# A change to a kernel

A Trainium2 kernel in raw Bass. Each change is traced through the code before it is run; then its result is given, and at the end why.

## The kernel

This version passes the check below. Parts that the changes do not touch are left out, as marked.

~~~python
from contextlib import ExitStack
import concourse.bass as bass
from concourse import mybir
F32 = mybir.dt.float32
I32 = mybir.dt.int32
F16 = mybir.dt.float16
ALU = mybir.AluOpType
ACT = mybir.ActivationFunctionType
AX = mybir.AxisListType
def gnn_kernel(nc, a, out):
    N, D = a["x"].shape
    E = a["src"].shape[0]
    NW, WN = 20, 125
    GT, TE = 5, 128
    GE = GT * TE
    NG = E // GE
    RING = 5
    CHUNK = 5
    NCH = NG // CHUNK
    WF = WN + 2
    assert NW * WN == N and NG * GE == E and NG % RING == 0 and NG <= 128
    R = a["L2_gnn_weight"].shape[0]
    H, HD = a["L3_gnn_a_src"].shape
    DH = D + H
# ... lines 25 to 27 left out
    NC, CN = 5, N // 5
    EPS = 1e-5
# ... lines 30 to 36 stand in the diff
    MM_STEPS = {0: 1, 2: R // 2, 3: 1}
    with ExitStack() as ctx:
        def sb(name, shape, dt=F32):
            return ctx.enter_context(nc.sbuf_tensor(name, shape, dt))
        def sem(name):
            return ctx.enter_context(nc.semaphore(name))
        h_table = nc.dram_tensor("h_table", (N, D), F32, kind="Internal").ap()
        xt_table = nc.dram_tensor("xt_table", (N * R, D), F32, kind="Internal").ap()
# ... lines 45 to 50 left out
        hh_table = nc.dram_tensor("hh_table", (N, DH), F32, kind="Internal").ap()
# ... lines 52 to 61 left out
        block_words = sb("block_words", [1, NBLK], I32)
        block_base = sb("block_base", [128, NBLK])
        stage = sb("stage", [128, 2 * CHUNK * GT * DH])
        rows_att = stage[:].rearrange("p (r j c) -> p r j c", r=2 * CHUNK, j=GT)
        rows = stage[:, 0:RING * GT * DH].rearrange("p (r j c) -> p r j c", r=RING, j=GT)
        attr = stage[:, RING * GT * DH:RING * GT * (DH + D)].rearrange("p (r j c) -> p r j c", r=RING, j=GT)
# ... lines 68 to 74 stand in the diff
        src_f = sb("src_f", [128, NG, GT])
        lanes = sb("lanes", [128, WF])
# ... lines 77 to 83 left out
        diag = scratch[:, 2 * GE + GT * DH:2 * GE + GT * DH + H * TE].rearrange("p (h e) -> p h e", h=H)
# ... lines 85 to 87 left out
        pieces = stage[0:NG, 0:2 * DH].rearrange("p (t c) -> p t c", t=2)
        piece_sel = stage[0:NG, CHUNK * GT * DH:CHUNK * GT * DH + 2 * N].rearrange("p (t n) -> p t n", t=2)
# ... lines 90 to 109 left out
        onehot = [sb("onehot", [128, GT, WF])[:],
# ... lines 111 to 138 left out
        bank = [psum[:, 512 * i:512 * i + 512] for i in range(8)]
# ... lines 140 to 145 left out
        raw = stage[0:NG, 0:3 * GE].bitcast(I32).rearrange("p (a e) -> p a e", a=3)
        flt = stage[0:NG, 3 * GE:7 * GE].rearrange("p (a e) -> p a e", a=4)
        starts_g = stage[0:NG, 7 * GE:8 * GE + 1]
        span_f = sb("span_f", [NG, 6])
        bounds = sb("bounds", [128, NW + RING + 1])
# ... lines 151 to 153 left out
        key_g, lane_g = stage[0:NG, 0:GE], pos_g
        in_w, order_w, kept_order = (inside, above), (order, stage[0:NG, GE:2 * GE]), stage[0:NG, 2 * GE:3 * GE]
        iotas = scratch[:, 7 * GE:7 * GE + (NG * GT + 1 + TE) // 2].bitcast(F16)
        tile_iota, lane_iota = iotas[:, 0:NG * GT], iotas[:, NG * GT + 1:NG * GT + 1 + TE]
        zeros = sb("zeros", [128, 320])
        place_of_group = sb("place_of_group", [NG, 2])
        before = sb("before", [128, 128])
        before_w = sb("before_w", [NG, NW])
        share = sb("share", [NG, NW])
        offset = sb("offset", [128, NW])
        base = sb("base", [NG, NW + RING])
# ... lines 165 to 175 stand in the diff
        TURN = GT * 320 + GT * TE
        turn_t = [scratch[:, TURN * q:TURN * q + GT * 320].bitcast(F16).rearrange("p (j t) -> p j t", j=GT) for q in range(2)]
        turn_p = [scratch[:, TURN * q + GT * 320:TURN * q + TURN].bitcast(F16).rearrange("p (j k e) -> p j k e", j=GT, k=2) for q in range(2)]
        s_edges, s_x, s_w, s_const = sem("edges_loaded"), sem("x_loaded"), sem("weights_loaded"), sem("constants_ready")
        s_flt, s_lists_t, s_lists = sem("lists_float"), sem("lists_transposed"), sem("lists_ready")
# ... lines 181 to 184 left out
        s_table = sem("table_written")
        s_x_new = {l: sem(f"x_new{l}") for l in (2, 3)}
# ... lines 187 to 193 stand in the diff
        s_sum = {l: sem(f"group_summed{l}") for l in (1, 2, 3)}
        s_mm_tiles, s_tile_t, s_tiles, s_keys, s_words = (sem(n) for n in ("tile_ranges", "tile_table_written", "tile_ranges_spread",
                                                                           "keys_ready", "block_ranges_ready"))
        s_hot, s_used, s_block, s_kept, s_agg = (sem(n) for n in ("hot_ready", "hot_used", "block_counted", "counts_kept", "window_aggregated"))
# ... lines 198 to 208 left out
        s_srcc = sem("s_src_compact")
        s_half = [sem(f"half_gathered{p}") for p in range(2)]
# ... lines 211 to 215 left out
        s_first, s_more, s_split, s_part = sem("group_summed_first"), sem("window_summed_more"), sem("pieces_split"), [sem(f"piece_written{b}") for b in range(CHUNK)]
# ... lines 217 to 221 left out
        s_gp, s_sd, s_fin, s_ob, s_obt = sem("graph_sums"), sem("std_wanted"), sem("affine_ready"), sem("out_staged"), sem("out_transposed")
        s_sdr = sem("std_done")
# ... lines 224 to 230 stand in the diff
            return v.rearrange("(a d) -> a d", a=1).broadcast_to([n, v.shape[0]])
        def pairs(eng, step):
            for b in range(2):
                step(0, b, True)
            with eng.Fori(1, NW // 2) as i:
                for b in range(2):
                    step(i, b, False)
        def rings(eng, step, lo=0, hi=NG // RING):
            with eng.Fori(lo, hi) as i:
                for b in range(RING):
                    step(i, b)
        def decoded(eng, word):
            why = "the list holds windows of nodes"
            first = nc.s_assert_within(eng.snap(word & 31), 0, NW - 1, skip_runtime_bounds_check_because=why)
            end = nc.s_assert_within(eng.snap((word >> 5) & 31), 1, NW, skip_runtime_bounds_check_because=why)
            return first, end
        def word_of(eng, g, by=0):
            return eng.value_load(spans[0:1, by, bass.ds(g, 1)], min_val=0, max_val=32 * NW + NW - 1)
        def window_word(eng, g, by=0):
            return decoded(eng, word_of(eng, g, by))
        class Words:
            def __init__(self, eng):
                self.eng = eng
                self.regs = [[eng.alloc_register(f"word_{nc.next_id()}") for _ in range(2)] for _ in range(2)]
# ... lines 255 to 264 left out
        def visits_of(eng, first_end, first_visit, further_visit):
            first, end = first_end
# ... lines 267 to 272 left out
        def each_window(eng, g, first_visit, further_visit, by=0):
            visits_of(eng, window_word(eng, g, by), first_visit, further_visit)
        def chunks(eng, step):
            with eng.Fori(0, NCH // 2) as i:
                for p in range(2):
                    step(2 * i + p, i, p, False)
            step(NCH - 1, NCH // 2, 0, True)
# ... lines 280 to 296 left out
        def tiles_of_block(eng, block):
# ... lines 298 to 300 left out
            end = nc.s_assert_within(eng.snap(word >> 10), 1, NG * GT, skip_runtime_bounds_check_because=why)
# ... lines 302 to 319 left out
        def moved_in_two(eng, out_, in_, signal):
            for lo, hi in SPREAD:
                eng.dma_start(out_[lo:hi], in_[lo:hi]).then_inc(signal, 16)
        block = ctx.enter_context(nc.Block())
        @block.sync
        def _(sp):
# ... lines 326 to 340 left out
            sp.wait_ge(s_flt, 2)
# ... lines 342 to 368 left out
            with sp.Fori(0, NG // RING - 1) as i:
                for b in range(RING):
                    sp.wait_ge(s_add, RING * i + b + 1)
# ... lines 372 to 392 left out
        def _(pool):
# ... lines 394 to 415 left out
            nc.gpsimd.affine_select(out=ident[:], in_=ident[:], compare_op=ALU.not_equal, fill=1.0, base=0,
                                    pattern=[[-1, 128]], channel_multiplier=1).then_inc(s_const, 1)
# ... lines 418 to 433 left out
            for w in range(NW):
                nc.gpsimd.tensor_scalar(in_w[w % 2], win_g, float(w), None, ALU.is_equal).then_inc(s_inside, 1)
# ... lines 436 to 439 left out
            pool.sem_inc(s_share, 1)
            pool.wait_ge(s_spread_p, 1)
            nc.gpsimd.tensor_scalar(base[:, 0:NW], base[:, 0:NW], -1.0, None, ALU.add)
            pool.drain()
            nc.gpsimd.tensor_tensor(base[:, 0:NW], base[:, 0:NW], offset[0:NG, :], ALU.add)
            pool.drain()
            for w in range(NW):
                nc.gpsimd.tensor_scalar(in_w[w % 2], win_g, float(w), base[:, w:w + 1], ALU.is_equal, ALU.mult)
# ... lines 448 to 489 stand in the diff
                nc.scalar.activation(rstd[:], rstd[:], ACT.Sqrt).then_inc(s_std, 1)
                act.wait_ge(s_rstd, l + 1)
                with act.Fori(0, NW) as w:
                    nc.scalar.activation(out_(w), window(x, w), ACT.Relu,
                                         bias=shift[:, bass.ds(w, 1)], scale=rstd[:, bass.ds(w, 1)]).then_inc(s_h[l], 1)
            def turned(l, blocks):
                def step(i, b, first):
                    act.wait_ge(s_nt, NT_BASE[l] + 2 * i + b + 1)
                    if not first:
                        act.wait_ge(s_mm, MM_BASE[l] + MM_STEPS[l] * (2 * i + b - 1))
                    nc.scalar.activation(nodesT_b[:, b, 0:blocks * WN], bank[b][:, 0:blocks * WN], ACT.Copy
                                         ).then_inc(s_ntc, 1)
                pairs(act, step)
            normed(0, lambda w: acc[:, bass.ds(w, 1), 0:D].rearrange("p w d -> p (w d)"))
            def keep_counts(w, b, k):
                block = PER_WINDOW * w + k
                act.wait_ge(s_block, block + 1)
                nc.scalar.activation(counts[:, b, :, BN * k:BN * k + BN],
                                     bank[4 + (b + k) % 2][0:WN, 0:KEYS].rearrange("p (n a) -> p a n", a=NW), ACT.Copy).then_inc(s_kept, 1)
# ... lines 509 to 518 left out
            def keep_prefix():
                act.wait_ge(s_prefix, 1)
                nc.scalar.activation(base[:, 0:NW], bank[7][0:NG, 300:300 + NW], ACT.Copy)
                nc.scalar.activation(offset[:], bank[7][:, 300 + NW:300 + 2 * NW], ACT.Copy).then_inc(s_spread_p, 1)
# ... lines 523 to 528 left out
            def relu_rows(i, b):
                act.wait_ge(s_add, RING * i + b + 1)
                nc.scalar.activation(rows[:, b, :, 0:D], rows[:, b, :, 0:D], ACT.Relu).then_inc(s_relu, 1)
            def relu_and_scale(i, b):
                relu_rows(i, b)
                g = RING * i + b
                act.wait_ge(s_lane, g + 1)
                for j in range(GT):
                    low, high = (moves[:, k, bass.ds(g, 1), j] for k in (2, 3))
# ... lines 538 to 540 left out
                last.then_inc(s_turn, 1)
# ... lines 542 to 581 left out
            def attention_unsorted():
                visits = Visits(act)
                def visit(w):
                    v = visits.next()
                    act.wait_ge(s_oht, v)
                    nc.scalar.activation(onehot_t[:, 0:4 * TE], bank[0][0:WN, :], ACT.Copy)
                    nc.scalar.activation(onehot_t[:, 4 * TE:], bank[1][0:WN, 0:TE], ACT.Copy).then_inc(s_ohtc, 1)
                    act.wait_ge(s_dec, v)
                    nc.scalar.activation(decay[:], decay[:], ACT.Exp).then_inc(s_dexp, 1)
                    act.wait_ge(s_arg, v)
                    nc.scalar.activation(weight[:], score[:], ACT.Exp).then_inc(s_exp, 1)
                with act.Fori(0, NG) as g:
                    each_window(act, g, visit, visit)
            def attention_sorted():
# ... lines 596 to 602 left out
                def select(b, word, loads):
                    act.wait_ge(s_drow[b], 16 * loads)
                    def visit(ahead):
                        def body(w):
                            v = visits.next()
                            act.wait_ge(s_sdst, act.snap(v + 1) if ahead else v)
                            nc.scalar.activation(s_dst_wide[:, b % 2, CH - H:CH], window(s_dst, w), ACT.Copy)
                            nc.scalar.activation(node_sel[:, b % 2, :], dst_rows[:, b, :], ACT.Abs, bias=neg_node[:, bass.ds(w, 1)])
                            act.drain()
                            nc.scalar.activation(node_sel[:, b % 2, :], node_sel[:, b % 2, :], ACT.Relu,
                                                 bias=ones[0:WN, 0:1], scale=-1.0).then_inc(s_sel, 1)
                        return body
                    visits_of(act, word, visit(b == 0), visit(True))
# ... lines 616 to 618 left out
                def scores(c, i, p):
                    act.wait_ge(s_half[p], 16 * GT * CHUNK * (i + 1))
                    nc.scalar.activation(s_src_c[:], rows_att[:, CHUNK * p:CHUNK * p + CHUNK, :, D:DH].rearrange("p b j h -> p j b h"),
# ... lines 622 to 628 left out
                def select_and_load(c, b, p):
                    select(b, words.of(p, b), c + 1)
                    act.wait_ge(s_sel, visits.now())
# ... lines 632 to 638 stand in the diff
                words.load(0, 0)
                for b in range(CHUNK):
                    select_and_load(0, b, 0)
                scores(0, 0, 0)
                def step(c, i, p, tail):
                    act.wait_ge(s_wt, c + 1)
                    nc.scalar.activation(rows_att[:, CHUNK * p:CHUNK * p + CHUNK, :, D:DH].rearrange("p b j h -> p j b h"),
                                         weight_at[p], ACT.Copy).then_inc(s_wc, 1)
                    act.wait_ge(s_split, CHUNK * c + CHUNK)
                    act.sem_inc(s_seen, 1)
                    for b in range(CHUNK):
                        store_piece(c - 1, b)
                    if not tail:
                        for b in range(2, CHUNK):
                            select_and_load(c + 1, b, 1 - p)
                        scores(c + 1, i + p, 1 - p)
                chunks(act, step)
                act.wait_ge(s_pen3, 16 * CHUNK * (NCH + 1))
                act.wait_ge(s_split, NG + CHUNK)
# ... lines 658 to 676 left out
        def _(pe):
            pe.wait_ge(s_const, 1)
            pe.sem_inc(s_nt, 2)
            pe.sem_inc(s_used, KEEP)
            pe.wait_ge(s_keys, 1)
            for i, part in enumerate((key_g, lane_g, flt[:, 0, :], flt[:, 1, :], flt[:, 3, :])):
                if i == 4:
                    pe.wait_ge(s_flt, 2)
# ... lines 685 to 689 left out
            nc.tensor.transpose(bank[7][0:1, 0:NG], span_f[:, 2:3], ident[0:NG, 0:NG]).then_inc(s_lists_t, 1)
            pe.wait_ge(s_words, 1)
            nc.tensor.transpose(bank[7][0:1, 128:128 + NBLK], span_f[0:NBLK, 3:4], ident[0:NBLK, 0:NBLK]).then_inc(s_lists_t, 1)
            def prefix_of_shares():
                pe.wait_ge(s_share, 1)
                pe.wait_ge(s_nb, NB_BASE[0] + NW // 2 - 2)
                nc.tensor.matmul(bank[7][0:NG, 300:300 + NW], before[0:NG, 0:NG], share[:], start=True, stop=True)
                nc.tensor.matmul(bank[7][:, 300 + NW:300 + 2 * NW], ones[0:NG, :], before_w[:], start=True, stop=True).then_inc(s_prefix, 1)
                pe.wait_ge(s_spread_p, 1)
            def turn(l, blocks):
                def step(i, b, first):
                    pe.wait_ge(s_nb, NB_BASE[l] + 2 * i + b + 1)
                    if not first:
                        pe.wait_ge(s_ntc, NTC_BASE[l] + 2 * i + b - 1)
                    for k in range(blocks):
                        last = nc.tensor.transpose(bank[b][:, WN * k:WN * k + WN], nodes_b[:, b, 128 * k:128 * k + 128],
                                                   ident[0:WN, 0:WN])
                    last.then_inc(s_nt, 1)
                return step
            def two_steps(first_step, second_step):
# ... lines 710 to 713 left out
                with pe.Fori(1, NW // 2) as i:
# ... lines 715 to 718 left out
            def sums(l, width, ready, after=lambda i, b: None):
                visits = Visits(pe)
                nc.tensor.matmul(bank[6][0:WN, 0:width], ident[:, 0:WN], zeros[:, 0:width], start=True, stop=True).then_inc(s_sum[l], 1)
# ... lines 722 to 733 stand in the diff
            seen = Visits(pe, GT * NBLK // NW)
            def count_block(w, b, k):
                block = PER_WINDOW * w + k
                out_ = bank[4 + (b + k) % 2][0:WN, :]
# ... lines 738 to 749 stand in the diff
                    pe.wait_ge(s_kept, PER_WINDOW * (v + 1) + 2)
# ... lines 751 to 805 left out
            permute(lambda k: ident[:], lambda o, n: zeros[:, 0:n], True, False).then_inc(s_turned, 1)
            def permute_group(i, b):
                pe.wait_ge(s_turn, RING * i + b + 1)
                for j in range(GT):
                    last = permute(lambda k: turn_p[b % 2][:, j, k, :], lambda o, n: turn_t[b % 2][:, j, o:o + n], False, False)
                last.then_inc(s_turned, 1)
            sums(1, D, lambda i, b: pe.wait_ge(s_relu, RING * i + b + 1), permute_group)
            permute(lambda k: ident[:], lambda o, n: zeros[:, 0:n], False, True).then_inc(s_turned, 1)
            pe.wait_ge(s_perm, 1)
# ... lines 815 to 863 left out
            pe.wait_ge(s_flt, 3)
            nc.tensor.transpose(bank[6][0:1, 0:NG], span_f[:, 2:3], ident[0:NG, 0:NG]).then_inc(s_lists_t, 1)
            pe.wait_ge(s_lists, 2)
            sums(2, D, lambda i, b: pe.wait_ge(s_rows[2][b], 16 * GT * (i + 1)))
# ... lines 868 to 876 left out
            def attention_unsorted():
                visits, tiles = Visits(pe), Visits(pe, GT)
                def group(b, p):
                    def visit(w):
# ... lines 881 to 901 left out
                        last.then_inc(s_sum[3], 1)
# ... lines 903 to 905 left out
            def attention_sorted():
                visits, spreads = Visits(pe), Visits(pe)
                def spread_s_dst(b, word):
                    def visit(first):
                        def body(w):
                            pe.wait_ge(s_sel, spreads.next())
                            for lo, hi in ((0, 512), (512, GE)):
                                last = nc.tensor.matmul(pre[:, lo:hi],
                                                        s_dst_wide[:, b % 2, CH - H - H * b:2 * CH - H - H * b],
                                                        node_sel[:, b % 2, lo:hi], start=first, stop=False)
                            last.then_inc(s_sdst, 1)
                        return body
                    visits_of(pe, word, visit(b == 0), visit(False))
                def sum_group(c, p, b):
                    q = (CHUNK * p + b) % 2
                    def visit(done):
                        def body(w):
                            pe.wait_ge(s_onehot[3], visits.next())
                            for j in range(GT):
                                last = nc.tensor.matmul(bank[5 + q][0:WF, 0:DH], onehot[q][:, j, :], rows_att[:, CHUNK * p + b, j, :],
                                                        start=(j == 0), stop=(j == GT - 1))
                            last.then_inc(done, 1)
                        return body
# ... lines 929 to 938 left out
                pe.sem_inc(s_sdst, 2)
                pe.sem_inc(s_more, 1)
# ... lines 941 to 943 left out
                def step(c, i, p, tail):
                    words.load(c + 1, 1 - p)
                    pe.wait_ge(s_lrelu, c + 1)
                    for k in range(2):
                        spread_s_dst(k, words.of(1 - p, k))
                    pe.wait_ge(s_expc, c + 1)
                    pe.sem_inc(s_seen, 1)
                    for j in range(GT):
                        last = nc.tensor.transpose(weight_bank[p][:, CH * j:CH * j + CH], run[:, TE * j:TE * j + TE], ident[0:CH, 0:CH])
                    last.then_inc(s_wt, 1)
                    for b, spread in enumerate(((2,), (3,), (4,), (), ())):
                        sum_group(c, p, b)
                        if not tail:
                            for k in spread:
                                spread_s_dst(k, words.of(1 - p, k))
                            if 4 in spread:
                                add_s_src(c + 1)
# ... lines 961 to 975 left out
        def _(dve):
            V = nc.vector
            dve.sem_inc(s_nb, 2)
            dve.sem_inc(s_ev, 2)
            ints = lambda t: t.bitcast(I32)
# ... lines 981 to 996 left out
            V.memset(flt[:, 3, GE - 1:GE], 1.0).then_inc(s_flt, 1)
# ... lines 998 to 1009 left out
            V.scalar_tensor_tensor(lane_g, win_g, -float(WN), flt[:, 1, :], ALU.mult, ALU.add).then_inc(s_keys, 1)
# ... lines 1011 to 1023 left out
            def span(windows):
                for q in range(2):
                    V.tensor_scalar(cmp[:, q, :], windows, span_f[:, q:q + 1], None, ALU.is_le)
                dve.drain()
                V.tensor_reduce(rank[:, 0:2], cmp[:], AX.X, ALU.add)
                dve.drain()
                V.tensor_scalar(rank[:, 2:3], rank[:, 1:2], 1.0, 32.0, ALU.add, ALU.mult)
                dve.drain()
                V.tensor_tensor(span_f[:, 2:3], rank[:, 2:3], rank[:, 0:1], ALU.add)
                dve.drain()
# ... lines 1034 to 1046 left out
            V.tensor_copy(span_f[:, 2:3], span_f[:, 2:3]).then_inc(s_flt, 1)
            dve.wait_ge(s_x, 32)
            with dve.Fori(0, NW) as w:
# ... lines 1050 to 1053 left out
            tile_no = tile_iota[0:NBLK, :]
            V.tensor_scalar(low_, tiles_of[:, 0, :], block_edge[:, 1:2], None, ALU.is_le)
            dve.drain()
            V.scalar_tensor_tensor(over, tiles_of[:, 1, :], block_edge[:, 0:1], low_, ALU.is_ge, ALU.mult)
            dve.drain()
            V.scalar_tensor_tensor(high_, tile_no, 1.0, over, ALU.add, ALU.mult)
            V.scalar_tensor_tensor(low_, tile_no, float(NG * GT), over, ALU.subtract, ALU.mult)
# ... lines 1061 to 1066 left out
            V.tensor_scalar(r[:, 3:4], r[:, 1:2], float(NG * GT), None, ALU.add)
            V.tensor_scalar(r[:, 4:5], r[:, 0:1], 1.0, 1024.0, ALU.max, ALU.mult)
            dve.drain()
# ... lines 1070 to 1079 stand in the diff
            V.tensor_copy(block_words[:], bank[7][0:1, 128:128 + NBLK]).then_inc(s_lists, 1)
            dve.drain()
# ... lines 1082 to 1084 left out
            dve.drain()
            for k in range(2):
# ... lines 1087 to 1094 stand in the diff
                                       bounds[:, bass.ds(w, 1)],
                                       lane_of.rearrange("p (j n) -> p j n", j=1).broadcast_to([128, GT, WN]),
                                       ALU.subtract, ALU.is_equal).then_inc(s_onehot[l], 1)
            def onehots_att(g, w, q, nodes, width):
                V.scalar_tensor_tensor(onehot[q][:, :, 0:width],
                                       nodes[:, bass.ds(g, 1), :].rearrange("p g (j n) -> p (g j) n", n=1).broadcast_to([128, GT, width]),
                                       bounds[:, bass.ds(w, 1)],
                                       lane_att[:, 0:width].rearrange("p (j n) -> p j n", j=1).broadcast_to([128, GT, width]),
                                       ALU.subtract, ALU.is_equal).then_inc(s_onehot[3], 1)
# ... lines 1104 to 1106 left out
                return reg
            def held(reg):
# ... lines 1109 to 1117 stand in the diff
                dve.wait_ge(s_zero[l], 1)
                def add_pending(b):
                    w = held(pending)
                    dve.drain()
                    dve.wait_ge(s_sum[l], visits.now())
                    V.tensor_tensor(acc[:, bass.ds(w, 1), 0:width].rearrange("p w d -> p (w d)"),
                                    acc[:, bass.ds(w, 1), 0:width].rearrange("p w d -> p (w d)"),
                                    bank[6 + b % 2][0:WN, 0:width], ALU.add)
                def step(i, b):
                    g = RING * i + b
                    last = ring_before(b)
                    before(i, b)
                    def first_visit(w):
                        visits.next()
                        if last % 2 != b % 2:
                            onehots(g, w, l, b % 2, nodes)
                            add_pending(last)
                        else:
# ... lines 1136 to 1142 stand in the diff
                        onehots(g, w, l, b % 2, nodes)
                        hold(pending, w)
                    each_window(dve, g, first_visit, further_visit, by=int(l == 2))
                    after(i, b)
                rings(dve, step)
                visits.next()
                add_pending(RING - 1)
            made = Visits(dve, GT * NBLK // NW)
# ... lines 1151 to 1164 stand in the diff
                                     ).then_inc(s_scanned, 1)
            def stage0(v, b):
# ... lines 1167 to 1238 left out
            V.tensor_copy(order, ints(above))
            V.tensor_copy(pos_g, ints(inside))
            dve.drain()
            V.tensor_copy(above, ints(rel_g))
            V.tensor_copy(inside, ints(win_g))
# ... lines 1244 to 1248 left out
            for i in range(4):
                for j in range(GT):
                    q = i * GT + j
                    last = V.tensor_copy(moves[:, i, :, j], bank[q // 4][:, 128 * (q % 4):128 * (q % 4) + NG])
            last.then_inc(s_moves, 1)
            def add_attr(i, b):
                dve.wait_ge(s_rows[1][b], 16 * GT * (i + 1))
                dve.wait_ge(s_attr[b], 16 * (i + 1))
                V.tensor_tensor(rows[:, b, :, 0:D], rows[:, b, :, 0:D], attr[:, b, :, :], ALU.add).then_inc(s_add, 1)
            def turn_edges(i, b):
                g = RING * i + b
                dve.wait_ge(s_turned, g if b else g + 1)
                for j in range(GT):
                    lane, tile = (moves[:, k, bass.ds(g, 1), j] for k in range(2))
# ... lines 1263 to 1269 stand in the diff
            for k in range(2):
                V.tensor_copy(flat(moves[:, k, :, :])[:, 0:HALF], bank[2 * k][:, 0:HALF])
                last = V.tensor_copy(flat(moves[:, k, :, :])[:, HALF:], bank[2 * k + 1][:, 0:NG * GT - HALF])
            last.then_inc(s_perm, 1)
            def stage1(i, b, first):
                if not first:
                    dve.wait_ge(s_nt, NT_BASE[1] + 2 * i + b - 1)
                w = 2 * i + b
# ... lines 1278 to 1283 stand in the diff
                    V.bn_stats(st1[:, m, bass.ds(c, 1), :].rearrange("p c s -> p (c s)"), z1T[:, m, bass.ds(CN * c, CN)])
# ... lines 1285 to 1297 left out
            with dve.Fori(0, NC) as c:
# ... lines 1299 to 1360 left out
            def stage_h(l):
                def step(i, b, first):
                    dve.wait_ge(s_h[l], 2 * i + b + 1)
                    if not first:
                        dve.wait_ge(s_nt, NT_BASE[l] + 2 * i + b - 1)
                    V.tensor_copy(nodes_b[:, b, 0:D], window(h, 2 * i + b)).then_inc(s_nb, 1)
                return step
            def take2(i, b, first):
                if not first:
                    dve.wait_ge(s_xt[b], 32 * i)
# ... lines 1371 to 1401 stand in the diff
            dve.drain()
            V.scalar_tensor_tensor(x[:], acc[:, :, 0:D], 0.0, x[:], ALU.max, ALU.add).then_inc(s_x_new[2], 1)
            dve.drain()
            with dve.Fori(0, NW) as w:
                statistics(w, window(x, w))
            norm(3)
            def take3(i, b, first):
# ... lines 1409 to 1419 left out
                                ).then_inc(s_ev, 1)
# ... lines 1421 to 1428 stand in the diff
            def attention_unsorted():
# ... lines 1430 to 1432 left out
                def group(c, p, i):
                    def run_group(b):
                        g = CHUNK * c + b
                        rows_b = rows_att[:, bass.ds(b + CHUNK * p, 1), :, :].rearrange("p r j c -> p (r j) c")
                        def visit(w):
                            v = visits.next()
                            mine = acc[:, bass.ds(w, 1), :].rearrange("p w d -> p (w d)")
                            dve.wait_ge(s_half[p], 16 * GT * CHUNK * (i + 1))
# ... lines 1441 to 1443 left out
                            for j in range(GT):
                                s_src = rows_b[:, j, D:DH].rearrange("p (h e) -> p h e", e=1).broadcast_to([128, H, TE])
                                V.tensor_tensor(diag, ident[:].rearrange("p (h e) -> p h e", h=1).broadcast_to([128, H, TE]), s_src,
# ... lines 1447 to 1449 left out
                                pen = penalty[:, TE * j:TE * j + TE].rearrange("p (h e) -> p h e", h=1).broadcast_to([WN, 4, TE])
# ... lines 1451 to 1489 left out
                            dve.wait_ge(s_sum[3], v)
# ... lines 1491 to 1498 stand in the diff
                        group(c, p, i)(b)
                chunks(dve, step)
            def attention_sorted():
                visits, more, pending = Visits(dve), Visits(dve), [window_register() for _ in range(2)]
                more.next()
                def add_pending(c, b, p, closing):
# ... lines 1505 to 1513 left out
                    dve.wait_ge(s_part[b], stored)
# ... lines 1515 to 1521 stand in the diff
                    n = level_.shape[1]
# ... lines 1523 to 1540 left out
                def group(c, p, b, before):
                    q = (CHUNK * p + b) % 2
                    def first_visit(w):
                        onehots_att(CHUNK * c + b, w, q, dst_k, WF)
                        if b == 0:
                            dve.wait_ge(s_wc, c + 1)
                        mine = rows_att[:, CHUNK * p + b, :, 0:D].rearrange("p j (h d) -> p j h d", h=H)
                        V.tensor_tensor(mine, mine,
                                        weight_at[p][:, :, b, :].rearrange("p j (h e) -> p j h e", e=1).broadcast_to([128, GT, H, HD]),
                                        ALU.mult).then_inc(s_msgc, 1)
                        if before:
                            add_pending(*before, True)
                        hold(pending[q], w)
# ... lines 1554 to 1559 left out
                def step(c, i, p, tail):
                    for b in range(CHUNK):
                        group(c, p, b, (c, b - 1, p) if 0 < b < CHUNK - 1 else None)
                    if not tail:
                        words.load(c + 1, 1 - p)
                        scores(c + 1)
                    add_pending(c, CHUNK - 2, p, True)
                    add_pending(c, CHUNK - 1, p, True)
# ... lines 1568 to 1641 left out
~~~

## The check

Each version is built for the chip and then run in the instruction-level simulator with its race detector on. The run must end, and the outputs must be finite and agree with the reference within bounds. A version can fail by a data race, a semaphore race, a deadlock, NaN or inf, wrong values, a read of memory that it has not written, or a refusal by the build. The simulator fills memory that was never written with NaN and refuses most reads of bytes that still belong to an earlier tile.

## Change 1, to the kernel above

~~~diff
--- before.py
+++ after.py
@@ -30,7 +30,7 @@
     BIG = 1e30
     SLOPE = 0.2
     WEIGHT_LOADS = 20
-    BN, KEEP = 25, 8
+    BN, KEEP = 25, 4
     PER_WINDOW = WN // BN
     NBLK, KEYS = NW * PER_WINDOW, BN * NW
     assert WN % BN == 0 and KEYS <= 512 and N == 2500 and NG * GT < 1024 and NBLK <= 128
@@ -68,7 +68,6 @@
         src_idx = sb("src_idx", [128, NG + 2 * CHUNK, GT], I32)
         rel_idx = sb("rel_idx", [128, NG + RING, GT], I32)
         dst_f = sb("dst_f", [128, NG, GT])
-        slot = sb("slot", [128, 2 * CHUNK, GT], I32)
         spans = sb("spans", [1, 2, NG + CHUNK], I32)
         chunk_spans = sb("chunk_spans", [1, NCH + 1, 2], I32)
         shifted = sb("shifted", [1, NCH + 1, CHUNK], I32)
@@ -165,11 +164,11 @@
         moves = sb("moves", [128, 4, NG, GT])
         moves_flat = moves[:].rearrange("p k g j -> p (k g j)")
         masked = moves_flat[0:WN, 0:H * TE].rearrange("p (h e) -> p h e", h=H)
-        key = src_f[:].rearrange("p g j -> p (g j)")
-        src_lane = moves[:, 0, :, :].rearrange("p g j -> p (g j)")
+        TILES = NG * GT
+        src_lane, key = moves_flat[:, 0:TILES + 1], moves_flat[:, TILES + 1:2 * TILES + 2]
         tiles_of = stage[0:NBLK, 5200:5200 + 2 * NG * GT].rearrange("p (t n) -> p t n", t=2)
-        hot_key = stage[:, 5200:5200 + KEEP * KEYS // 2].bitcast(F16).rearrange("p (r k) -> p r k", r=KEEP)
-        hot_lane = stage[:, 7200:7200 + KEEP * 64].bitcast(F16).rearrange("p (r k) -> p r k", r=KEEP)
+        hot_key = stage[:, 5200:5200 + KEEP * KEYS].bitcast(F16).rearrange("p (r t k) -> p r t k", r=KEEP, t=2)
+        hot_lane = stage[:, 7200:7200 + KEEP * 128].bitcast(F16).rearrange("p (r t k) -> p r t k", r=KEEP, t=2)
         counts = stage[0:WN, 8200:8200 + 2 * NW * WN].rearrange("p (q a n) -> p q a n", q=2, a=NW)
         level, run, top = (moves_flat[0:CH, GE * k:GE * k + GE] for k in range(3))
         level2, run2, top2 = (moves_flat[0:H, GE * k:GE * k + 2 * NG] for k in range(3))
@@ -187,7 +186,7 @@
         s_xt = [sem(f"xt_written{b}") for b in range(2)]
         s_hh = [sem(f"hh_written{b}") for b in range(2)]
         s_ones, s_zero = sem("ones_in_acc"), {l: sem(f"acc_zero{l}") for l in (1, 2, 3)}
-        s_slot = {l: sem(f"slot_ready{l}") for l in (1, 2, 3)}
+        s_free = {l: sem(f"rows_free{l}") for l in (1, 2)}
         s_rows = {l: [sem(f"rows_gathered{l}_{b}") for b in range(RING)] for l in (1, 2)}
         s_attr = [sem(f"attr_loaded{b}") for b in range(RING)]
         s_onehot = {l: sem(f"onehot_ready{l}") for l in (1, 2, 3)}
@@ -224,7 +223,7 @@
         s_wrel = sem("w_rel_loaded")
         s_pen, s_pent = sem("starts_ready"), sem("start_table_written")
         s_share, s_prefix, s_digits, s_digits_t, s_moves = (sem(n) for n in ("shares_ready", "shares_summed", "digits_ready", "digits_turned", "moves_ready"))
-        s_lane, s_turn, s_turned, s_perm, s_posi = sem("lanes_ready"), sem("turns_ready"), sem("edges_turned"), sem("permuted_out"), sem("positions_ready")
+        s_lane, s_turn, s_turned, s_perm, s_src_lane, s_src_f = sem("lanes_ready"), sem("turns_ready"), sem("edges_turned"), sem("permuted_out"), sem("src_lanes_ready"), sem("src_nodes_ready")
         s_begun = sem("gathers_begun")
         s_elu, s_elud, s_out = sem("elu_arg"), sem("elu_done"), sem("out_written")
         def row_bc(v, n):
@@ -448,42 +447,52 @@
                 pool.drain()
                 last = nc.gpsimd.tensor_tensor(pos_g, pos_g, in_w[w % 2], ALU.add)
             last.then_inc(s_ranked, 1)
-            def gathers(l, table, width, written):
+            def gathers(l, idx, table, width, written):
                 for s, n in written:
                     pool.wait_ge(s, n)
-                def step(i, b):
-                    pool.wait_ge(s_slot[l], RING * i + b + 1)
-                    pool.sem_inc(s_begun, 1)
+                for g in range(NG):
+                    b = g % RING
+                    if g >= RING:
+                        pool.wait_ge(s_free[l], g - RING + 2)
+                        pool.sem_inc(s_begun, 1)
                     for j in range(GT):
                         pool.indirect_dma_start(rows[:, b, j, 0:width], None, table,
-                                                bass.IndirectOffsetOnAxis(ap=slot[:, b, j:j + 1], axis=0)
+                                                bass.IndirectOffsetOnAxis(ap=idx[:, g, j:j + 1], axis=0)
                                                 ).then_inc(s_rows[l][b], 16)
-                rings(pool, step)
             pool.wait_ge(s_nb, NB_BASE[0] + NW)
             nc.gpsimd.memset(acc[:], 0.0).then_inc(s_zero[1], 1)
-            gathers(1, h_table, D, [(s_table, 32)])
+            gathers(1, src_idx, h_table, D, [(s_table, 32)])
             pool.wait_ge(s_perm, 1)
-            nc.gpsimd.iota(moves[:, 2, :, :].rearrange("p g j -> p (g j)"), [[TE, NG * GT]], base=0, channel_multiplier=1,
-                           allow_small_or_imprecise_dtypes=True).then_inc(s_posi, 1)
+            past, _, position, _ = (moves[:, k, :, :].rearrange("p g j -> p (g j)") for k in range(4))
+            src_nodes = src_f[:].rearrange("p g j -> p (g j)")
+            nc.gpsimd.iota(position, [[TE, NG * GT]], base=0, channel_multiplier=1, allow_small_or_imprecise_dtypes=True)
             pool.wait_ge(s_nb, NB_BASE[1] + NW)
             nc.gpsimd.memset(acc[:], 0.0).then_inc(s_zero[2], 1)
-            gathers(2, xt_table, D, [(s_xt[b], 32 * NW // 2) for b in range(2)])
+            pool.wait_ge(s_src_lane, 1)
+            for w in range(1, NW):
+                pool.drain()
+                nc.gpsimd.tensor_scalar(past, position, offset[:, w:w + 1], float(WN), ALU.is_ge, ALU.mult)
+                pool.drain()
+                last = nc.gpsimd.tensor_tensor(src_nodes, src_nodes, past, ALU.add)
+            last.then_inc(s_src_f, 1)
+            gathers(2, rel_idx, xt_table, D, [(s_xt[b], 32 * NW // 2) for b in range(2)])
             pool.wait_ge(s_x_new[2], 1)
             nc.gpsimd.memset(acc[:], 0.0).then_inc(s_zero[3], 1)
             for b in range(2):
                 pool.wait_ge(s_hh[b], 32 * NW // 2)
-            def gather_att(c, i, p, tail):
-                for b in range(CHUNK):
-                    pool.wait_ge(s_slot[3], CHUNK * c + b + 1)
+            for g in range(NG):
+                at = g % (2 * CHUNK)
+                if g >= 2 * CHUNK:
+                    pool.wait_ge(s_split, CHUNK + g - 2 * CHUNK + 1)
                     pool.sem_inc(s_begun, 1)
-                    for j in range(GT):
-                        pool.indirect_dma_start(rows_att[:, CHUNK * p + b, j, :], None, hh_table,
-                                                bass.IndirectOffsetOnAxis(ap=slot[:, CHUNK * p + b, j:j + 1], axis=0)
-                                                ).then_inc(s_half[p], 16)
-            chunks(pool, gather_att)
+                for j in range(GT):
+                    pool.indirect_dma_start(rows_att[:, at, j, :], None, hh_table,
+                                            bass.IndirectOffsetOnAxis(ap=src_idx[:, g, j:j + 1], axis=0)
+                                            ).then_inc(s_half[at // CHUNK], 16)
         @block.scalar
         def _(act):
             act.sem_inc(s_kept, 2)
+            act.sem_inc(s_split, CHUNK)
             act.sem_inc(s_ntc, 2)
             def normed(l, out_=lambda w: window(h, w)):
                 act.wait_ge(s_var, l + 1)
@@ -632,7 +641,6 @@
                     load_dst(CHUNK * c + CHUNK + b, b)
                 words = Words(act)
                 act.wait_ge(s_ev, EV_BASE[3] + NW)
-                act.sem_inc(s_split, CHUNK)
                 for b in range(CHUNK):
                     load_dst(b, b)
                 load_penalties(0)
@@ -722,12 +730,14 @@
                 def step(i, b):
                     def visit(w):
                         pe.wait_ge(s_onehot[l], visits.next())
-                        for j in range(GT):
-                            last = nc.tensor.matmul(bank[6 + b % 2][0:WN, 0:width], onehot[b % 2][:, j, 0:WN], rows[:, b, j, 0:width],
-                                                    start=(j == 0), stop=(j == GT - 1))
-                        last.then_inc(s_sum[l], 1)
+                        made = [nc.tensor.matmul(bank[6 + b % 2][0:WN, 0:width], onehot[b % 2][:, j, 0:WN], rows[:, b, j, 0:width],
+                                                 start=(j == 0), stop=(j == GT - 1)) for j in range(GT)]
+                        made[-1].then_inc(s_sum[l], 1)
+                        return made
+                    def first_visit(w):
+                        visit(w)[0].then_inc(s_free[l], 1)
                     ready(i, b)
-                    each_window(pe, RING * i + b, visit, visit, by=int(l == 2))
+                    each_window(pe, RING * i + b, first_visit, visit, by=int(l == 2))
                     after(i, b)
                 rings(pe, step)
             no_16 = zeros[:].bitcast(F16)
@@ -738,12 +748,14 @@
                 first, end = tiles_of_block(pe, block)
                 pe.wait_ge(s_kept, block + 1)
                 nc.tensor.matmul(out_[:, 0:KEYS], no_16[:, 0:WN], no_16[:, 0:KEYS], start=True, stop=False)
-                with pe.Fori(first, end):
+                with pe.Fori(first, end, 2):
                     v = seen.next()
                     r = bass.ds(place_in_ring(pe, v), 1)
                     pe.wait_ge(s_hot, v)
-                    nc.tensor.matmul(out_[:, 0:KEYS], hot_lane[:, r, 0:WN].rearrange("p r k -> p (r k)"),
-                                     hot_key[:, r, :].rearrange("p r k -> p (r k)"), start=False, stop=False).then_inc(s_used, 1)
+                    for k in range(2):
+                        last = nc.tensor.matmul(out_[:, 0:KEYS], hot_lane[:, r, k, 0:WN].rearrange("p r k -> p (r k)"),
+                                                hot_key[:, r, k, :].rearrange("p r k -> p (r k)"), start=False, stop=False)
+                    last.then_inc(s_used, 1)
                 nc.tensor.matmul(out_[:, 0:1], no_16[:, 0:WN], no_16[:, 0:1], start=False, stop=True).then_inc(s_block, 1)
             def aggregate(v, b, lo, hi):
                 if lo == 0:
@@ -1070,10 +1082,12 @@
             V.scalar_tensor_tensor(span_f[0:NBLK, 3:4], r[:, 3:4], r[:, 2:3], r[:, 4:5], ALU.mult, ALU.add).then_inc(s_words, 1)
             dve.wait_ge(s_lists_t, 1)
             dve.sem_inc(s_rank, 1)
+            V.memset(key[:, TILES:], -1.0)
+            V.memset(src_lane[:, TILES:], 0.0)
             for i, t in enumerate((key, src_lane, dst_f, src_idx, dst_k)):
                 for j in range(GT):
                     q = i * GT + j
-                    to = t.rearrange("p (g j) -> p g j", j=GT)[:, :, j] if i < 2 else t[:, 0:NG, j]
+                    to = t[:, 0:TILES].rearrange("p (g j) -> p g j", j=GT)[:, :, j] if i < 2 else t[:, 0:NG, j]
                     V.tensor_copy(to, bank[q // 4][:, 128 * (q % 4):128 * (q % 4) + NG])
             dve.wait_ge(s_lists_t, 3)
             V.tensor_copy(spans[0:1, 0, 0:NG], bank[7][0:1, 0:NG])
@@ -1087,8 +1101,6 @@
                 V.tensor_tensor(chunk_spans[:, :, k], shifted[:, :, 3 * k], shifted[:, :, 3 * k + 1], ALU.bitwise_or)
             dve.drain()
             V.tensor_tensor(chunk_spans[:, :, 0], chunk_spans[:, :, 0], shifted[:, :, 2], ALU.bitwise_or)
-            def fill_slot(idx, g, b, l):
-                V.tensor_copy(slot[:, b, :], idx[:, bass.ds(g, 1), :].rearrange("p g j -> p (g j)")).then_inc(s_slot[l], 1)
             def onehots(g, w, l, q, nodes=dst_f):
                 V.scalar_tensor_tensor(onehot[q][:, :, 0:WN],
                                        nodes[:, bass.ds(g, 1), :].rearrange("p g (j n) -> p (g j) n", n=1).broadcast_to([128, GT, WN]),
@@ -1109,9 +1121,7 @@
                 return nc.s_assert_within(dve.snap(reg), 0, NW - 1, skip_runtime_bounds_check_because="it holds a window of nodes")
             def hold(reg, w):
                 dve.reg_add(reg, dve.snap(w), 0)
-            def sums(l, width, idx, before, after=lambda i, b: None):
-                for b in range(RING - 1):
-                    fill_slot(idx, b, b, l)
+            def sums(l, width, before, after=lambda i, b: None):
                 visits, pending = Visits(dve), window_register()
                 nodes = src_f if l == 2 else dst_f
                 V.tensor_copy(lane_of, lanes[:, 0:WN])
@@ -1136,7 +1146,6 @@
                             add_pending(last)
                             onehots(g, w, l, b % 2, nodes)
                         hold(pending, w)
-                        fill_slot(idx, g + RING - 1, last, l)
                     def further_visit(w):
                         visits.next()
                         add_pending(b)
@@ -1151,14 +1160,17 @@
             def hot_block(w, b, k):
                 block = PER_WINDOW * w + k
                 first, end = tiles_of_block(dve, block)
-                with dve.Fori(first, end) as t:
+                with dve.Fori(first, end, 2) as t:
                     v = made.next()
                     r = bass.ds(place_in_ring(dve, v), 1)
+                    keys, lanes_ = key[:, bass.ds(t, 2)], src_lane[:, bass.ds(t, 2)]
                     dve.wait_ge(s_used, v)
-                    V.tensor_scalar(hot_key[:, r, :].rearrange("p r k -> p (r k)"), tile_iota[:, 0:KEYS], block_base[:, bass.ds(block, 1)],
-                                    key[:, bass.ds(t, 1)], ALU.add, ALU.is_equal)
-                    V.tensor_scalar(hot_lane[:, r, 0:WN].rearrange("p r k -> p (r k)"), tile_iota[:, 0:WN], src_lane[:, bass.ds(t, 1)],
-                                    None, ALU.is_equal).then_inc(s_hot, 1)
+                    for k in range(2):
+                        V.tensor_scalar(hot_key[:, r, k, :].rearrange("p r k -> p (r k)"), tile_iota[:, 0:KEYS],
+                                        block_base[:, bass.ds(block, 1)], keys[:, k:k + 1], ALU.add, ALU.is_equal)
+                        last = V.tensor_scalar(hot_lane[:, r, k, 0:WN].rearrange("p r k -> p (r k)"), tile_iota[:, 0:WN],
+                                               lanes_[:, k:k + 1], None, ALU.is_equal)
+                    last.then_inc(s_hot, 1)
             def scan_order(w):
                 dve.wait_ge(s_inside, w + 1)
                 V.tensor_tensor_scan(order_w[w % 2], in_w[w % 2], zeros[0:NG, 0:1].broadcast_to([NG, GE]), 0.0, ALU.add, ALU.add
@@ -1263,7 +1275,7 @@
                     V.tensor_scalar(turn_t[b % 2][:, j, 0:NG * GT], tile_iota, tile, None, ALU.is_equal)
                     last = V.tensor_scalar(turn_p[b % 2][:, j, 1, :], lane_iota, lane, None, ALU.is_equal)
                 last.then_inc(s_lane, 1)
-            sums(1, D, src_idx, add_attr, turn_edges)
+            sums(1, D, add_attr, turn_edges)
             dve.wait_ge(s_turned, NG + 2)
             HALF = (NG * GT + 1) // 2
             flat = lambda t: t.rearrange("p g j -> p (g j)")
@@ -1278,6 +1290,19 @@
                 V.tensor_tensor(nodes_b[:, b, 0:D], acc[:, bass.ds(w, 1), 0:D].rearrange("p w d -> p (w d)"),
                                 window(h, w), ALU.add).then_inc(s_nb, 1)
             pairs(dve, stage1)
+            low, high, place, spare2 = (flat(moves[:, k, :, :]) for k in range(4))
+            V.tensor_copy(ints(spare2), high)
+            dve.drain()
+            V.tensor_single_scalar(ints(high), ints(spare2), 15, ALU.bitwise_and)
+            V.tensor_single_scalar(ints(spare2), ints(spare2), 4, ALU.arith_shift_right)
+            dve.drain()
+            V.scalar_tensor_tensor(flat(rel_idx[:, 0:NG, :]), ints(high), 2048.0, low, ALU.mult, ALU.add)
+            V.tensor_copy(flat(src_f[:]), ints(spare2)).then_inc(s_src_lane, 1)
+            for q in range(2):
+                V.tensor_copy(span_f[:, q:q + 1], place_of_group[:, q:q + 1])
+            dve.drain()
+            span(offset[0:NG, 1:NW])
+            V.tensor_copy(span_f[:, 0:1], span_f[:, 0:1]).then_inc(s_flt, 1)
             with dve.Fori(0, NC) as c:
                 for m in range(KH):
                     dve.wait_ge(s_z1, KH * c + m + 1)
@@ -1371,31 +1396,12 @@
                 for q in range(R // 2):
                     dve.wait_ge(s_mm, MM_BASE[2] + R // 2 * (2 * i + b) + q + 1)
                     V.tensor_copy(xt_out[:, b, 2 * D * q:2 * D * q + 2 * D], bank[2 + q][0:WN, :]).then_inc(s_ev, 1)
-            low, high, place, spare2 = (flat(moves[:, k, :, :]) for k in range(4))
-            V.tensor_copy(ints(spare2), high)
-            dve.drain()
-            V.tensor_single_scalar(ints(high), ints(spare2), 15, ALU.bitwise_and)
-            V.tensor_single_scalar(ints(spare2), ints(spare2), 4, ALU.arith_shift_right)
-            dve.drain()
-            V.scalar_tensor_tensor(flat(rel_idx[:, 0:NG, :]), ints(high), 2048.0, low, ALU.mult, ALU.add)
-            V.tensor_copy(flat(src_f[:]), ints(spare2))
-            dve.wait_ge(s_posi, 1)
-            dve.drain()
-            for w in range(1, NW):
-                V.tensor_scalar(low, place, offset[:, w:w + 1], float(WN), ALU.is_ge, ALU.mult)
-                dve.drain()
-                V.tensor_tensor(flat(src_f[:]), flat(src_f[:]), low, ALU.add)
-                dve.drain()
-            for q in range(2):
-                V.tensor_copy(span_f[:, q:q + 1], place_of_group[:, q:q + 1])
-            dve.drain()
-            span(offset[0:NG, 1:NW])
-            V.tensor_copy(span_f[:, 0:1], span_f[:, 0:1]).then_inc(s_flt, 1)
             staged_and_taken(stage_h(2), take2)
             dve.wait_ge(s_lists_t, 4)
             V.tensor_copy(spans[0:1, 1, 0:NG], bank[6][0:1, 0:NG]).then_inc(s_lists, 1)
             dve.wait_ge(s_lists, 2)
-            sums(2, D, rel_idx, lambda i, b: None)
+            dve.wait_ge(s_src_f, 1)
+            sums(2, D, lambda i, b: None)
             dve.drain()
             V.tensor_tensor(acc[:, :, 0:D], acc[:, :, 0:D], bias_rel[:].rearrange("p (a d) -> p a d", a=1).broadcast_to([WN, NW, D]),
                             ALU.add)
@@ -1421,8 +1427,6 @@
                 dve.drain()
             staged_and_taken(stage_h(3), take3)
             V.tensor_copy(lane_att, lanes[:])
-            for b in range(2 * CHUNK):
-                fill_slot(src_idx, b, b, 3)
             dve.wait_ge(s_zero[3], 1)
             heads = lambda t: t.rearrange("p (h d) -> p h d", h=H)
             dve.drain()
@@ -1491,8 +1495,8 @@
                             V.tensor_tensor(mine, mine, bank[6][0:WN, 0:DH], ALU.add)
                             dve.drain()
                         each_window(dve, g, visit, visit)
-                        V.tensor_copy(slot[:, bass.ds(b + CHUNK * p, 1), :].rearrange("p g j -> p (g j)"),
-                                      src_idx[:, bass.ds(g + 2 * CHUNK, 1), :].rearrange("p g j -> p (g j)")).then_inc(s_slot[3], 1)
+                        dve.drain()
+                        dve.sem_inc(s_split, 1)
                     return run_group
                 def step(c, i, p, tail):
                     with dve.Fori(0, CHUNK) as b:
@@ -1515,7 +1519,6 @@
                     last = V.tensor_copy(split[96:WF, b, :], bank[5 + q][96:WF, 0:DH])
                     if closing:
                         last.then_inc(s_split, 1)
-                        fill_slot(src_idx, CHUNK * c + b + 2 * CHUNK, CHUNK * p + b, 3)
                 def backwards(t):
                     return t[:, ::-1]
                 def maxima(penalties, level_, run_, top_):
~~~

### Trace

1. Hunks in order.
   - KEEP goes from 8 to 4.
   - Buffer `slot` is dropped.
   - `src_lane` and `key` become 626-column slices of `moves_flat`; `hot_key` and `hot_lane` gain a pair axis.
   - `s_slot` becomes `s_free`; `s_posi` becomes `s_src_lane` and `s_src_f`.
   - Pool gathers are unrolled and read `src_idx` and `rel_idx` directly. Pool also finishes `src_f`.
   - ACT's `sem_inc(s_split, CHUNK)` moves to its start.
   - PE adds `s_free` on the first matmul of each first visit.
   - `count_block` and `hot_block` step by 2.
   - DVE gets two memsets, loses `fill_slot`, does the digit split and `span` before the layer 1 statistics, and waits `s_src_f`. The unsorted path increments `s_split`.

2. Sizes. CHUNK = 5 with an odd NCH and `NG <= 128` fit NG = 125, which gives TILES = 625. KEYS = 25*20 = 500. `hot_key` is 5200 to 5200+2000 = 7200 words, which is 4000 fp16 = 4*2*500. `hot_lane` is 7200 to 7712, which is 1024 fp16 = 4*2*128. Both spans equal the old ones and end before `counts` at 8200. SBUF use shrinks by `slot`.

3. Aliasing of `key`. `src_lane` is words 0..625 and `key` is 626..1251, inside the 2500 words of `moves`. Could a writer of `moves` destroy `key` early? The first printed writer after `key` is filled is the DVE loop `V.tensor_copy(moves[:, i, :, j], ...)`, after the hot blocks in DVE order, and DVE alone reads `key`. `src_f` is no longer the key. Its new first write is the copy from `ints(spare2)`, before any read as nodes.

4. Pairs of tiles. For a block with tiles 3..6 (end 6), t = 3 and 5, so tile 6 is also visited. Does it add counts? Its keys lie outside this block's 500, so `hot_key` is zero there. A wanted tile is still met only once. At the far end t = 624 reads columns 624 and 625. `V.memset(key[:, TILES:], -1.0)` wrote column 625, and base plus iota is never -1. `src_lane[:, TILES:]` is zeroed too, so no unwritten word is read. `ds(624, 2)` ends at 626, the slice width. The inner `k` shadows the argument only after `block` and `out_` are formed.

5. Ring of pairs. PE preloads `s_used` with 4 and increments once per pair. v = 4 passes at once. v = 5 needs 5, so the first pair is consumed before its slot returns. `s_hot` rises on the last write of a pair, on the in-order DVE. `place_in_ring` is left out. A ring of 4 needs the index to follow KEEP, and nothing printed says otherwise. `Fori(first, end, 2)` with an odd length relies on a less-than test, which the printed lines do not show either.

6. Layer 1 and 2 reuse of `rows`. g = 5 overwrites row 0 after `s_free >= 2`; g = 64 needs 61; g = 124 needs 121 of 125. Value g-3 means that the first matmul of group g-4 completed. Is every matmul of group g-5 complete then, further visits included? The Trainium skill (TensorE: Matmul & The Clock Gate) says matmuls start and complete in program order, so yes. DVE's add and ACT's relu precede through `s_add` and `s_relu`. PE needs only group g-4, already gathered, so there is no cycle.

7. Counting DMAs. `s_rows[l][b]` rises by 80 per group, and waits are for 80*(i+1). Group g+5 is issued only after PE used g, so its partial increments cannot fill group g's count. The shared-semaphore hazard of the Trainium skill (DMA: Bandwidth & Descriptors) does not arise.

8. First gathers without `s_slot`. Could they write `stage[0:6600]` while it is live? For layer 1, pool still waits `s_nb` at `NB_BASE[0] + NW` and `s_table` 32. The last staged window follows its counts, so PE has finished with `hot_key` (5200 up). `order_w[1]` and `kept_order` are also in that area. The scan of `order_w[1]` precedes pool's rank work, and pool issues gathers after its own loop. The homes of `order`, `above` and `pos_g` are left out, so a later DVE read of that area cannot be shown. `src_idx` was copied and drained before stage 0. For layer 2, `s_xt` complete means the tables are computed; for attention, `s_hh` complete follows `s_x_new[2]`, hence the last layer 2 sum.

9. `src_f` handover. Pool writes `position` = `moves[:, 2]` after `s_perm`, while DVE touches only blocks 0, 1 and 3. ACT's reads of block 3 ended before `s_turned` reached NG+2. Pool writes `past` = block 0. Does DVE still read `low`? Its last read, into `rel_idx`, precedes the increment of `s_src_lane` on the in-order DVE. The same increment publishes `rel_idx` for gathers(2). Pool drains before each dependent op for w = 1..19, and the last add raises `s_src_f`, awaited before layer 2 one-hots. Both operands are SBUF, legal for Pool, and each core reads its own partitions. 19 additions match the removed loop.

10. Moved `span`. It writes `span_f[:, 2:3]`, already transposed earlier (`s_lists_t` 3 was awaited), and raises `s_flt` to 3, read later by PE into bank 6. PE's position is unchanged. Its temporaries `cmp` and `rank` run now beside layer 1 matmuls. Their storage is left out, so an alias with a live tensor cannot be shown.

11. Attention. g = 10 waits `s_split >= 6`: ACT's 5 plus the close of group 0. g = 124 waits 120, which closes group 114, the same slot 4. Sorted closes run b = 0, 1, 2, then 3, 4, in order. Can DVE increments alone make 6? ACT's 5 sit at its program start, and DVE's closes depend on later ACT work. ACT's own wait for `CHUNK*c + CHUNK` keeps its value. The unsorted path now drains and increments once per group after `s_sum[3]`, so pool proceeds there too. `s_half` of one half cannot mix chunks, as group 10 follows group 0's close.

12. `s_begun` now rises 120 times per layer in layers 1 and 2. No printed line waits on it, so no count is broken in sight.

13. Weighing. No fault is shown. The riskiest new access is the gather over `rows` released by the next group's first matmul, closed by `pool.wait_ge(s_free[l], g - RING + 2)` with in-order matmuls. The residual risk is an early gather or the moved `span` meeting a hidden alias, which would be a data race. The forecast is a pass.

Verdict before the run: it passes the check (chance of passing: 77 in 100).

### Result

The version passed the check.

## Why change 1 passed

A near version failed with a data race:

~~~text
RaceCondition: Single-core race (core 0)
WRITE(stage) without proper synchronization with prior op READ(stage) which is Activation instruction #1749, but this WRITE is only synchronized with Activation instructions through #1718. The current op is SDMA packets on SWDGE queue 0 (qPoolDynamic) engines 0,1,2,3,4,5,6,7,8,9,10,11,12,13,14,15 (#1300 on engine 0).
Prior Instruction I-8288 : ACT Activation wait:S[half_gathered0]>=400 out=[dt.float32@s_src_c_set:[[200, 128], [1, 200]]] in=[dt.float32@stage_set+256:[[13200, 128], [264, 5], [1320, 5], [1, 8]], 0, 1, 0] func=ActivationFunctionType.Copy  update:S[s_src_compact]++1
[cut]
~~~

From that version to this one:

~~~diff
--- before.py
+++ after.py
@@ -484,5 +484,5 @@
                 at = g % (2 * CHUNK)
                 if g >= 2 * CHUNK:
-                    pool.wait_ge(s_split, g - 2 * CHUNK + 1)
+                    pool.wait_ge(s_split, CHUNK + g - 2 * CHUNK + 1)
                     pool.sem_inc(s_begun, 1)
                 for j in range(GT):
@@ -493,4 +493,5 @@
         def _(act):
             act.sem_inc(s_kept, 2)
+            act.sem_inc(s_split, CHUNK)
             act.sem_inc(s_ntc, 2)
             def normed(l, out_=lambda w: window(h, w)):
@@ -641,5 +642,4 @@
                 words = Words(act)
                 act.wait_ge(s_ev, EV_BASE[3] + NW)
-                act.sem_inc(s_split, CHUNK)
                 for b in range(CHUNK):
                     load_dst(b, b)
~~~

The easiest place to break was the attention gather's reuse of `rows_att`. With `slot` gone, `s_split` now releases it, and that semaphore carries a head start of CHUNK = 5 from `act.sem_inc(s_split, CHUNK)`. Pool must count past it: `pool.wait_ge(s_split, CHUNK + g - 2 * CHUNK + 1)`. Group 10 then needs 6, so the head start alone is not enough and DVE's close of group 0 is required. That close comes after `dve.wait_ge(s_wc, c + 1)`. ACT raises `s_wc` in program order after its `scores` copy of half 0, so the gather comes after that read as well.

The near version waited `g - 2 * CHUNK + 1`, which is 1 for group 10 and 5 for group 14. ACT's five met all of these before its `scores(0, 0, 0)`. The message shows this: the prior READ is the ACT copy from `stage_set+256` under `half_gathered0]>=400`, chunk 0's `s_src` read, and the unsynchronized WRITE is SDMA packets on `qPoolDynamic`. Which gather wrote is not printed; group 10 or a close follower is likely.

The rule here is that a wait which must prove a real release on a preloaded semaphore has to add the preload. Moving the increment to ACT's start also gives it on the path outside `attention_sorted`, where the printed DVE line now adds `dve.sem_inc(s_split, 1)`. That path's run is not shown.

On a chip. No chip run of this version is shown, and a pass in the simulator leaves that open.

The trace in hindsight. The forecast was right. Step 11 decided it: group 10 needs 6, ACT's 5 plus the close of group 0, and group 124 needs 120, the close of group 114 in the same slot 4. Both recount correctly. It did not name ACT's `scores` read, which the near version's message shows as the access at stake, and step 13 ranked the `s_free` reuse as riskier.



NG = 125 in step 2 was inferred, since E is not printed. Steps 5, 8 and 10 rested on left-out lines: `place_in_ring`, the homes of `order`, `above` and `pos_g`, and those of `cmp` and `rank`. The pass settles these doubts for the simulator on the tested inputs only.

To carry over. When a gather's release moves onto an existing semaphore, add every increment made before the first real release, and check that the first wait's value cannot be met by those alone. Then check that the release follows every engine's read of the buffer.
